# A change to a kernel

A Trainium2 kernel in Tile for eight cores. Each change is traced through the code before it is run; then its result is given, and at the end why.

## The inputs

From the reference program:

~~~python
kernel_name = 'mk_cond_resid_d1_seqx_r4_689616'
~~~

The reference program's inputs, by name, type and shape, before any split over the cores:

~~~text
x: bfloat16 [2, 1024, 256]
cond_1024: bfloat16 [2, 256]
L0_cond_w_q: bfloat16 [256, 256]
L0_cond_b_q: bfloat16 [256]
L0_cond_w_k: bfloat16 [256, 256]
L0_cond_b_k: bfloat16 [256]
L0_cond_w_v: bfloat16 [256, 256]
L0_cond_b_v: bfloat16 [256]
L0_cond_w_o: bfloat16 [256, 256]
L0_cond_b_o: bfloat16 [256]
L0_cond_w_f1: bfloat16 [256, 1024]
L0_cond_b_f1: bfloat16 [1024]
L0_cond_w_f2: bfloat16 [1024, 256]
L0_cond_b_f2: bfloat16 [256]
L0_cond_w_ada: bfloat16 [256, 1536]
L0_cond_b_ada: bfloat16 [1536]
~~~

## The kernel

This version passes the check below.

~~~python
import math
import numpy as np
import concourse.bass as bass
import concourse.mybir as mybir
from concourse.libnrt import (
    TRN2_NUM_CORES_PER_NODE,
    PhysicalAddress,
    get_dma_mask_from_physical,
    logical_to_physical_core_id,
)
from concourse.kernels.custom_comms.operand import DstId, remote_transfer
AF = mybir.ActivationFunctionType
OP = mybir.AluOpType
AX = mybir.AxisListType
BF = mybir.dt.bfloat16
F32 = mybir.dt.float32
NODE = TRN2_NUM_CORES_PER_NODE
D, H, HD, FF = 256, 16, 16, 1024
P = 128
EPS = 1e-7
MAXT = float(np.float32(1.0 - 1e-5))
A = float(np.arctanh(np.float64(MAXT)))
LNA2 = 2.0 * math.log(A)
def _beta(a, b):
    return math.exp(math.lgamma(a) + math.lgamma(b) - math.lgamma(a + b))
C = _beta(HD / 2, 0.5) / _beta(D / 2, 0.5)
LNC = math.log(C)
TINY = 1e-18
VW = HD + 1
KW = 2 * 128
KVW = KW + H * VW
ZMIN, ZMAX = 1e-25, 1e30
def input_shard_spec():
    return {
        "x": ("core_a", ("core_b", "hbm"), None),
        "cond_1024": ("core_a", None),
    }
def _engines(ps, pd, taken, n):
    free = get_dma_mask_from_physical(ps, pd) & ~taken
    mine = [e for e in range(16) if free >> e & 1][:n]
    assert len(mine) == n
    return sum(1 << e for e in mine)
def kernel(tc, ins, outs):
    nc = tc.nc
    V, S, G, T = nc.vector, nc.scalar, nc.gpsimd, nc.tensor
    x_d = ins["x"]
    cond_d = ins["cond_1024"]
    w = lambda n: ins["L0_cond_" + n]
    out_d = outs[0]
    from contextlib import ExitStack
    ctx = ExitStack()
    with ctx:
        cp = ctx.enter_context(tc.tile_pool(name="const", bufs=1))
        wp = ctx.enter_context(tc.tile_pool(name="work", bufs=2))
        pp = ctx.enter_context(tc.tile_pool(name="probs", bufs=3))
        ps_s = ctx.enter_context(tc.tile_pool(name="ps_s", bufs=2, space=bass.MemoryType.PSUM))
        ps_o = ctx.enter_context(tc.tile_pool(name="ps_o", bufs=1, space=bass.MemoryType.PSUM))
        ps_m = ctx.enter_context(tc.tile_pool(name="ps_m", bufs=2, space=bass.MemoryType.PSUM))
        S.preload_act_table_set("natural_log_exp_and_others")
        xt = cp.tile([P, 2, D], BF, name="xt")
        nc.sync.dma_start(out=xt[:], in_=x_d[0].rearrange("(t p) d -> p t d", p=P))
        wada = cp.tile([P, 2, 6 * D], BF, name="wada")
        wada_v = w("w_ada").rearrange("(k p) n -> p k n", p=P)
        nc.sync.dma_start(out=wada[:, :, 0:512], in_=wada_v[:, :, 0:512])
        condT = cp.tile([P, 2], BF, name="condT")
        S.dma_start(out=condT[:], in_=cond_d.rearrange("o (k p) -> p (o k)", p=P))
        bada_r = cp.tile([1, 6 * D], BF, name="bada_r")
        S.dma_start(out=bada_r[:], in_=w("b_ada").rearrange("(o n) -> o n", o=1))
        wkqv = cp.tile([P, 2, 3 * D], BF, name="wkqv")
        rows4 = cp.tile([4, 3 * D], BF, name="rows4")
        for i, n in enumerate("kqv"):
            nc.sync.dma_start(out=rows4[2:4, i * D : (i + 1) * D], in_=w("b_" + n).rearrange("(o n) -> o n", o=1).broadcast_to([2, D]))
        for i, n in enumerate("kqv"):
            nc.sync.dma_start(out=wkqv[:, :, i * D : (i + 1) * D], in_=w("w_" + n).rearrange("(k p) n -> p k n", p=P))
        wf1 = cp.tile([P, 2, FF], BF, name="wf1")
        nc.sync.dma_start(out=wf1[:], in_=w("w_f1").rearrange("(k p) n -> p k n", p=P))
        comb = cp.tile([P, 8, 512], BF, name="comb")
        nc.sync.dma_start(out=comb[:, :, 0:D], in_=w("w_f2").rearrange("(k p) n -> p k n", p=P))
        nc.sync.dma_start(out=wada[:, :, 512:1536], in_=wada_v[:, :, 512:1536])
        wo2 = cp.tile([P, 2, 512], BF, name="wo2")
        nc.sync.dma_start(out=wo2[:, :, 0:D], in_=w("w_o").rearrange("(k p) n -> p k n", p=P))
        bf1_r = cp.tile([1, FF], BF, name="bf1_r")
        nc.sync.dma_start(out=bf1_r[:], in_=w("b_f1").rearrange("(o n) -> o n", o=1))
        bo2 = cp.tile([P, 2, D], BF, name="bo2")
        nc.sync.dma_start(out=bo2[:, 0], in_=w("b_o").rearrange("(o n) -> o n", o=1).broadcast_to([P, D]))
        bf2 = cp.tile([P, 2, D], BF, name="bf2")
        nc.sync.dma_start(out=bf2[:, 0], in_=w("b_f2").rearrange("(o n) -> o n", o=1).broadcast_to([P, D]))
        ones = cp.tile([P, P], BF, name="ones")
        V.memset(ones[:], 1.0)
        ident = cp.tile([P, P], BF, name="ident")
        hmask = cp.tile([P, 8, P], BF, name="hmask")
        G.memset(ident[:], 1.0)
        V.memset(hmask[:], 1.0)
        G.affine_select(out=ident[:], in_=ident[:], compare_op=OP.is_equal, fill=0.0, base=0,
                        pattern=[[-1, P]], channel_multiplier=1)
        G.affine_select(out=hmask[:], in_=hmask[:], compare_op=OP.is_ge, fill=0.0, base=0,
                        pattern=[[-HD, 8], [0, P]], channel_multiplier=1)
        G.affine_select(out=hmask[:], in_=hmask[:], compare_op=OP.is_ge, fill=0.0, base=HD - 1,
                        pattern=[[HD, 8], [0, P]], channel_multiplier=-1)
        gath = [cp.tile([P, 8, D], BF, name=f"gath{t}") for t in range(2)]
        for t in range(2):
            G.memset(gath[t][:], 0.0)
        sh4 = cp.tile([P, 2, 2], BF, name="sh4")
        recv = [cp.tile([P, 3, KVW], BF, name=f"recv{t}") for t in range(2)]
        kv = [cp.tile([P, KVW], BF, name=f"kv{t}") for t in range(2)]
        for t in range(2):
            V.memset(kv[t][:, KW:KVW].rearrange("p (h e) -> p h e", h=H)[:, :, HD:VW], 1.0)
        def chunk(c):
            return kv[c][:] if c < 2 else recv[(c - 2) // 3][:, (c - 2) % 3]
        def kT(c):
            return chunk(c)[:, 0:KW].rearrange("p (h n) -> p h n", h=2)
        def vv(c):
            return chunk(c)[:, KW:KVW].rearrange("p (h e) -> p h e", h=H)
        def small(name, shape):
            return wp.tile([P] + shape, F32, name=name)
        def act(out, in_, func, scale=1.0, bias=0.0, **kw):
            return S.activation(out, in_, func, bias=bias, scale=scale, **kw)
        tt, ts, stt = V.tensor_tensor, V.tensor_scalar, V.scalar_tensor_tensor
        def dot(in0, in1, accum, name, scale=1.0):
            j = wp.tile([P, D], F32, name=name)
            V.tensor_tensor_reduce(out=j[:], in0=in0, in1=in1, scale=scale, scalar=0.0, op0=OP.mult, op1=OP.add, accum_out=accum)
        def norm2(in_, accum, name, eng):
            if eng is S:
                j = wp.tile([P, D], F32, name=name)
                act(j[:], in_, AF.Square, accum_out=accum)
            else:
                dot(in_, in_, accum, name)
        with tc.collective(replica_groups=[list(range(8))], shared_outs=[recv[0][:], recv[1][:], gath[0][:], gath[1][:]], sems=4) as cc:
            sem_kv, sem_y = cc.sems[0:2], cc.sems[2:4]
            manual = tc.manual_schedule(engines={mybir.EngineType.PE, mybir.EngineType.Activation, mybir.EngineType.DVE, mybir.EngineType.Pool})
            manual.__enter__()
            def spin(n):
                warm = ps_s.tile([P, P], F32, name="s")
                for i in range(n):
                    T.matmul(warm[:], lhsT=ones[:], rhs=ones[:], start=True, stop=True)
            spin(34)
            wk = {}
            comb_ps = []
            def wf1_transposes(b):
                if b == 0:
                    comb_ps.append(ps_s.tile([P, 8, 2, P], BF, name="s"))
                for i in range(4 * b, 4 * b + 4):
                    for h in range(2):
                        T.transpose(comb_ps[0][:, i, h, :], wf1[:, h, i * P : (i + 1) * P], ident[:])
            def wf1_copy(i, eng):
                (V.tensor_copy if eng is V else S.copy)(comb[:, i : i + 2, D:512], comb_ps[0][:, i : i + 2].rearrange("p i h n -> p i (h n)"))
            W = wk["W"] = cp.tile([P, 2, 512], BF, name="W12G")
            pgs = []
            def w12g(h, cs):
                if cs[0] == 0:
                    pgs.append(ps_m.tile([P, 512], F32, name="pm"))
                for c in cs:
                    T.matmul(pgs[h][:], lhsT=comb[:, c, D + h * P : D + (h + 1) * P], rhs=comb[:, c, :], start=(c == 0), stop=(c == 7))
            bn = cp.tile([P, 2, 6], F32, name="bn1")
            mv = cp.tile([P, 2, 2], F32, name="mv1")
            x2 = cp.tile([P, 2], F32, name="x2")
            xc = cp.tile([P, 2, D], BF, name="xc")
            sm = small("lna", [12, 2])
            lnx, n1, d, L1, L2, e, vr, lnv, m1, lnM, w_, l2 = (sm[:, i, :] for i in range(12))
            rw = cp.tile([P, 2, 2], F32, name="rw")
            v_, si = rw[:, :, 0], rw[:, :, 1]
            for t in range(2):
                norm2(xt[:, t, :], x2[:, t : t + 1], "jx", S)
                V.bn_stats(out=bn[:, t, :], in_=xt[:, t, :])
            for t in range(2):
                V.bn_aggr(out=mv[:, t, :], in_=bn[:, t, :])
                ts(xc[:, t, :], xt[:, t, :], mv[:, t, 0:1], None, op0=OP.subtract)
            act(lnx, x2[:], AF.Ln, bias=TINY)
            act(n1, lnx, AF.Exp, scale=0.5)
            ts(d, n1, EPS, MAXT, op0=OP.max, op1=OP.min)
            act(L1, d, AF.Ln, scale=1.0, bias=1.0)
            act(L2, d, AF.Ln, scale=-1.0, bias=1.0)
            pT = ps_m.tile([P, 2, 2 * P], BF, name="pm")
            for t in range(2):
                for h in range(2):
                    T.transpose(pT[:, h, t * P : (t + 1) * P], xc[:, t, h * P : (h + 1) * P], ident[:])
            spin(9)
            pa = ps_m.tile([P, 4], F32, name="pm")
            for j in (2, 3, 0, 1):
                for k in range(2):
                    T.matmul(pa[:, j : j + 1], lhsT=wada[:, k, j * P : (j + 1) * P], rhs=condT[:, k : k + 1], start=(k == 0), stop=False, skip_group_check=True)
                T.matmul(pa[:, j : j + 1], lhsT=bada_r[0:1, j * P : (j + 1) * P], rhs=ones[0:1, 0:1], start=False, stop=True, skip_group_check=True)
            sc1 = cp.tile([P, 2], F32, name="sc1")
            sh2c = cp.tile([P, 2], BF, name="sh2c")
            shsq = cp.tile([P, 2], BF, name="shsq")
            xcT = cp.tile([P, 2, 2 * P], BF, name="xcT")
            sqT = cp.tile([P, 2, 2 * P], BF, name="sqT")
            tt(out=L1, in0=L1, in1=L2, op=OP.subtract)
            V.reciprocal(L2, L1)
            ts(sc1[:], pa[:, 2:4], 1.0, None, op0=OP.add)
            stt(out=e, in0=n1, scalar=EPS, in1=L2, op0=OP.max, op1=OP.mult)
            V.tensor_copy(sh4[:], pa[:, 0:2].unsqueeze(2).broadcast_to([P, 2, 2]))
            stt(out=vr, in0=e, scalar=4e-6, in1=e, op0=OP.mult, op1=OP.mult)
            ts(xcT[:, 0, :], pT[:, 0, :], sc1[:, 0:1], None, op0=OP.mult)
            ts(xcT[:, 1, :], pT[:, 1, :], sc1[:, 1:2], None, op0=OP.mult)
            tt(out=vr, in0=vr, in1=mv[:, :, 1], op=OP.add)
            act(lnv, vr, AF.Ln)
            act(v_, lnv, AF.Exp, scale=0.5)
            tt(out=shsq[:], in0=sh4[:, :, 0], in1=sh4[:, :, 0], op=OP.mult)
            ts(sh2c[:], sh4[:, :, 0], 2.0, None, op0=OP.mult)
            tt(out=sqT[:], in0=xcT[:], in1=xcT[:], op=OP.mult)
            pr4 = ps_s.tile([2, 2, 512], F32, name="s")
            def shift_rows(i, a, b):
                for k in range(2):
                    T.matmul(pr4[:, i, 0 : b - a], lhsT=sh4[:, k, :], rhs=wkqv[:, k, a:b], start=(k == 0), stop=(k == 1))
                S.copy(rows4[0:2, a:b], pr4[:, i, 0 : b - a])
            shift_rows(0, 0, 512)
            pn = ps_m.tile([P, 5], F32, name="pm")
            for h in range(2):
                T.matmul(pn[:, 4:5], lhsT=ones[:], rhs=shsq[:, h : h + 1], start=(h == 0), stop=(h == 1))
            for t in range(2):
                for h in range(2):
                    T.matmul(pn[:, t : t + 1], lhsT=xcT[:, h, t * P : (t + 1) * P], rhs=sh2c[:, h : h + 1], start=(h == 0), stop=(h == 1))
            for t in range(2):
                for h in range(2):
                    T.matmul(pn[:, 2 + t : 3 + t], lhsT=sqT[:, h, t * P : (t + 1) * P], rhs=ones[:, 0:1], start=(h == 0), stop=(h == 1))
            shift_rows(1, 512, 768)
            pKQ = [ps_o.tile([P, 512], F32, name=f"O{t}") for t in range(2)]
            pV = ps_s.tile([P, 2, D], F32, name="s")
            pys = [(pKQ[0][:], 0, 0, 512), (pV[:, 0], 0, 512, 768), (pKQ[1][:], 1, 0, 512), (pV[:, 1], 1, 512, 768)]
            for i, (o, t, a, b) in enumerate(pys):
                for k in range(2):
                    T.matmul(o, lhsT=xcT[:, k, t * P : (t + 1) * P], rhs=wkqv[:, k, a:b], start=(k == 0 and i != 3), stop=False, skip_group_check=True)
            wf1_transposes(0)
            s12 = cp.tile([P, 5], F32, name="s12")
            V.tensor_copy(s12[:], pn[:])
            stt(out=m1, in0=v_, scalar=s12[:, 4:5], in1=s12[:, 0:2], op0=OP.mult, op1=OP.add)
            tt(out=m1, in0=m1, in1=v_, op=OP.mult)
            tt(out=m1, in0=m1, in1=s12[:, 2:4], op=OP.add)
            act(lnM, m1, AF.Ln, bias=TINY)
            stt(out=l2, in0=lnM, scalar=-LNA2, in1=lnv, op0=OP.add, op1=OP.max)
            act(si, l2, AF.Exp, scale=0.5)
            hl = cp.tile([P, 2, 2, 2], BF, name="hl")
            V.tensor_copy(hl[:, :, :, 0], rw[:])
            tt(out=hl[:, :, :, 1], in0=rw[:], in1=hl[:, :, :, 0], op=OP.subtract)
            prT = ps_m.tile([4, 2, P], BF, name="pm")
            for t in range(2):
                T.transpose(prT[:, t, :], hl[:, t].rearrange("p a b -> p (a b)"), ident[:])
            wf1_copy(0, S)
            wf1_transposes(1)
            wf1_copy(2, S)
            rowsT = cp.tile([4, 2, P], BF, name="rowsT")
            V.tensor_copy(rowsT[:], prT[:])
            ts(l2, l2, -2.0 * LNC, None, op0=OP.add)
            wf1_copy(4, V)
            wf1_copy(6, V)
            for o, t, a, b in pys:
                T.matmul(o, lhsT=rowsT[:, t, :], rhs=rows4[:, a:b], start=False, stop=True, skip_group_check=True)
            def exchange(t):
                for arm in tc.SwitchCoreId([mybir.EngineType.Pool], n=NODE):
                    ps = arm.pa.phys
                    taken, transfers = 0, []
                    for d in (1, 2, 3):
                        pd = ps ^ d
                        e = _engines(ps, pd, taken, 5)
                        taken |= e
                        pa_ = PhysicalAddress.from_phys(pd)
                        transfers.append(remote_transfer(dst_ids=[DstId(rid=pa_.rid, pnc=pa_.pnc)], dma_engine_mask=e,
                                                         remote_sem=sem_kv[t].sem, src=kv[t][:], dst=recv[t][:, d - 1, :]))
                    cc.remote_dma_fused(transfers)
                cc.wait_inc(sem_kv[t], 15, acquire=[recv[t][:]])
            qm = [cp.tile([P, 2, 8, P], BF, name=f"qm{t}") for t in range(2)]
            qT = [cp.tile([P, 2, P], BF, name=f"qT{t}") for t in range(2)]
            v_f32 = cp.tile([P, 2, D], F32, name="v_f32")
            groups = [(0, [(pKQ[0][:], 2)]), (0, [(pV[:, 0], 1)]), (1, [(pKQ[1][:, 0:D], 1), (pV[:, 1], 1)]), (1, [(pKQ[1][:, D:512], 1)])]
            hv = []
            for g, n in enumerate((2, 1, 2, 1)):
                hv.append((cp.tile([P, n * D], BF, name=f"sq{g}"), cp.tile([P, n, H], F32, name=f"hs{g}"),
                           cp.tile([P, n], F32, name=f"tot{g}"), cp.tile([P, n, H], F32, name=f"f{g}")))
            def h_sq(g):
                o = 0
                for ap, n in groups[g][1]:
                    act(hv[g][0][:, o : o + n * D], ap, AF.Square)
                    o += n * D
            def h_red(g, a, n):
                sq, hs, tot, f = hv[g]
                V.tensor_reduce(out=hs[:, a : a + n].rearrange("p a h -> p (a h)"), in_=sq[:, a * D : (a + n) * D].rearrange("p (g e) -> p g e", e=HD), axis=AX.X, op=OP.add)
            def h_tree(g, a):
                sq, hs, tot, f = hv[g]
                v = sq[:, a * D : (a + 1) * D].rearrange("p (g e) -> p g e", e=HD)
                for n in (8, 4, 2, 1):
                    b = hs[:, a].unsqueeze(2) if n == 1 else cp.tile([P, H, n], F32, name=f"tree{g}{n}")[:]
                    G.tensor_tensor(out=b, in0=v[:, :, 0:n], in1=v[:, :, n : 2 * n], op=OP.add)
                    v = b
            def h_tot(g):
                sq, hs, tot, f = hv[g]
                V.tensor_reduce(out=tot[:], in_=hs[:], axis=AX.X, op=OP.add)
            def h_ln(g):
                sq, hs, tot, f = hv[g]
                act(hs[:], hs[:], AF.Ln, scale=1.0 / (A * A), bias=TINY)
                act(tot[:], tot[:], AF.Ln, scale=1.0 / (A * A * C * C), bias=TINY)
            def h_max(g):
                sq, hs, tot, f = hv[g]
                t, n = groups[g][0], tot.shape[1]
                stt(out=hs[:], in0=hs[:], scalar=l2[:, t : t + 1], in1=tot[:].unsqueeze(2).broadcast_to([P, n, H]), op0=OP.max, op1=OP.max)
            def h_exp(g):
                sq, hs, tot, f = hv[g]
                act(f[:], hs[:], AF.Exp, scale=-0.5)
            def h_mul(eng, out, src, g, a):
                eng.tensor_tensor(out=out, in0=src.rearrange("p (h e) -> p h e", h=H), in1=hv[g][3][:, a, :].unsqueeze(2).broadcast_to([P, H, HD]), op=OP.mult)
            kq = [cp.tile([P, 2, H, HD], BF, name=f"kq{t}") for t in range(2)]
            def h_tr(t, a, pq=None):
                if pq is None:
                    pq = ps_m.tile([P, 2, P], BF, name="pm")[:]
                for h in range(2):
                    T.transpose(pq[:, h, :], kq[t][:, a].rearrange("p h e -> p (h e)")[:, h * P : (h + 1) * P], ident[:])
                return pq
            def mask(eng, t, hg):
                half, h0 = hg // 2, (hg % 2) * 4
                eng.tensor_tensor(out=qm[t][:, half, h0 : h0 + 4], in0=qT[t][:, half].unsqueeze(1).broadcast_to([P, 4, P]), in1=hmask[:, h0 : h0 + 4], op=OP.mult)
            h_sq(0)
            h_red(0, 0, 2)
            h_tot(0)
            h_sq(1)
            h_tree(1, 0)
            h_ln(0)
            w12g(0, range(8))
            h_max(0)
            S.copy(v_f32[:, 0], pV[:, 0])
            h_exp(0)
            h_tot(1)
            h_ln(1)
            h_mul(V, kq[0][:, 1], pKQ[0][:, D:512], 0, 1)
            h_max(1)
            h_exp(1)
            h_mul(V, kq[0][:, 0], pKQ[0][:, 0:D], 0, 0)
            h_sq(2)
            h_mul(G, vv(0)[:, :, 0:HD], v_f32[:, 0], 1, 0)
            S.copy(v_f32[:, 1], pV[:, 1])
            pqk = ps_s.tile([P, 2, 2, 512], BF, name="s")
            pq = h_tr(0, 1, pqk[:, 0, :, 0:P])
            pk = h_tr(0, 0, pqk[:, 1, :, 0:P])
            w12g(1, range(8))
            S.copy(qT[0][:], pq)
            S.copy(kT(0), pk)
            mask(V, 0, 0)
            mask(V, 0, 1)
            h_tree(2, 1)
            exchange(0)
            h_red(2, 0, 1)
            h_tot(2)
            h_ln(2)
            S.copy(W[:, 0, :], pgs[0][:])
            mask(V, 0, 2)
            mask(V, 0, 3)
            h_max(2)
            h_exp(2)
            h_mul(G, vv(1)[:, :, 0:HD], v_f32[:, 1], 2, 1)
            h_mul(V, kq[1][:, 0], pKQ[1][:, 0:D], 2, 0)
            V.tensor_copy(W[:, 1, :], pgs[1][:])
            O = [None, None]
            def scores(t, c, half):
                sp = ps_s.tile([P, 2, 512], F32, name="s")
                for j in range(2):
                    T.matmul(sp[:, j, :], lhsT=kT(c)[:, half, :], rhs=qm[t][:, half, 4 * j : 4 * j + 4, :].rearrange("p h q -> p (h q)"), start=True, stop=True)
                return sp
            def probs(sp):
                pt = pp.tile([P, 2, 4, P], BF, name="pt")
                act(pt[:].rearrange("p c h q -> p c (h q)"), sp[:], AF.Exp, scale=0.25)
                return pt
            def values(t, c, half, pt):
                if O[t] is None:
                    O[t] = ps_o.tile([P, H * VW], F32, name=f"O{t}")
                for hh in range(8):
                    hd = half * 8 + hh
                    T.matmul(O[t][:, hd * VW : (hd + 1) * VW], lhsT=pt[:, hh // 4, hh % 4, :], rhs=vv(c)[:, hd, :],
                             start=(c == 0 and hd == 0), stop=(c == 7), skip_group_check=True)
            def second_half():
                pk = h_tr(1, 0)
                V.tensor_copy(kT(1), pk)
                exchange(1)
                yield
                h_sq(3)
                h_red(3, 0, 1)
                h_tot(3)
                yield
                h_ln(3)
                h_max(3)
                yield
                h_exp(3)
                h_mul(V, kq[1][:, 1], pKQ[1][:, D:512], 3, 0)
                pq = h_tr(1, 1)
                V.tensor_copy(qT[1][:], pq)
                yield
                for hg in range(4):
                    mask(V, 1, hg)
            def weights():
                def spread(src, n, name):
                    o = cp.tile([P, n, P], BF, name=name)
                    G.tensor_copy(o[:], src.unsqueeze(2).broadcast_to([P, n, P]))
                    return o
                condB = spread(condT[:], 2, "condB")
                def adaB(c0, name, bias=0.0):
                    pb = ps_m.tile([P, D], F32, name="pm")
                    for k in range(2):
                        T.matmul(pb[:], lhsT=condB[:, k, :], rhs=wada[:, k, c0 : c0 + D], start=(k == 0), stop=False)
                    T.matmul(pb[:], lhsT=ones[0:1, :], rhs=bada_r[0:1, c0 : c0 + D], start=False, stop=True)
                    o = cp.tile([P, D], BF, name=name)
                    ts(o[:], pb[:], bias, None, op0=OP.add)
                    return o
                gaB = adaB(512, "gaB")
                yield
                wk["scB"] = adaB(1024, "scB", 1.0)
                yield
                wk["gmB"] = gmB = adaB(1280, "gmB")
                yield
                G.tensor_tensor(out=wo2[:, :, D:512], in0=wo2[:, :, 0:D], in1=gaB[:].unsqueeze(1).broadcast_to([P, 2, D]), op=OP.mult)
                G.tensor_tensor(out=bo2[:, 1], in0=bo2[:, 0], in1=gaB[:], op=OP.mult)
                G.tensor_tensor(out=bf2[:, 1], in0=bf2[:, 0], in1=gmB[:], op=OP.mult)
                pc = ps_m.tile([P, 16], F32, name="pm")
                for h in range(2):
                    cs = slice(768 + h * P, 768 + (h + 1) * P)
                    for k in range(2):
                        T.matmul(pc[:, h : h + 1], lhsT=wada[:, k, cs], rhs=condT[:, k : k + 1], start=(k == 0), stop=False, skip_group_check=True)
                    T.matmul(pc[:, h : h + 1], lhsT=bada_r[0:1, cs], rhs=ones[0:1, 0:1], start=False, stop=True, skip_group_check=True)
                for c in range(8):
                    T.matmul(pc[:, 2 + c : 3 + c], lhsT=bf1_r[0:1, c * P : (c + 1) * P], rhs=ones[0:1, 0:1], start=True, stop=True, skip_group_check=True)
                cols = cp.tile([P, 10], BF, name="cols")
                V.tensor_copy(cols[:], pc[:, 0:10])
                shc, b1c = cols[:, 0:2], cols[:, 2:10]
                yield
                shB = spread(shc, 2, "shB")
                pb = ps_m.tile([P, 2], F32, name="pm")
                for h in range(2):
                    for c in range(8):
                        T.matmul(pb[:, h : h + 1], lhsT=comb[:, c, h * P : (h + 1) * P], rhs=cols[:, 2 + c : 3 + c], start=(c == 0), stop=(c == 7), skip_group_check=True)
                yield
                b1f = cp.tile([P, 2], F32, name="b1f")
                V.tensor_copy(b1f[:], pb[:])
                b1h = cp.tile([P, 2, 2], BF, name="b1h")
                V.tensor_copy(b1h[:, 0], b1f[:])
                tt(out=b1h[:, 1], in0=b1f[:], in1=b1h[:, 0], op=OP.subtract)
                b1B = spread(b1h[:].rearrange("p a b -> p (a b)"), 4, "b1B")
                yield
                yield
                yield
                b1W = wk["b1W"] = cp.tile([P, D], F32, name="b1W")
                pb = ps_m.tile([P, D], F32, name="pm")
                for h in range(2):
                    for a in range(2):
                        T.matmul(pb[:, h * P : (h + 1) * P], lhsT=b1B[:, 2 * a + h, :], rhs=ident[:], start=(a == 0), stop=(a == 1), skip_group_check=True)
                V.tensor_copy(b1W[:], pb[:])
                yield
                shW = wk["shW"] = cp.tile([P, D], F32, name="shW")
                pb = ps_m.tile([P, D], F32, name="pm")
                for k in range(2):
                    T.matmul(pb[:], lhsT=shB[:, k, :], rhs=W[:, k, 0:D], start=(k == 0), stop=(k == 1))
                V.tensor_copy(shW[:], pb[:])
                yield
                pv = ps_m.tile([P, 2, 2], F32, name="pm")
                for h in range(2):
                    for k in range(2):
                        T.matmul(pv[:, h, 0:1], lhsT=W[:, k, D + h * P : D + (h + 1) * P], rhs=cols[:, k : k + 1], start=(k == 0), stop=(k == 1), skip_group_check=True)
                    for c in range(8):
                        T.matmul(pv[:, h, 1:2], lhsT=comb[:, c, D + h * P : D + (h + 1) * P], rhs=cols[:, 2 + c : 3 + c], start=(c == 0), stop=(c == 7), skip_group_check=True)
                Wx = wk["Wx"] = cp.tile([P, 2, 3], BF, name="Wx")
                ts(Wx[:, :, 0], shc, 2.0, None, op0=OP.mult)
                ts(Wx[:, :, 1:3], pv[:], 2.0, None, op0=OP.mult)
                kr = cp.tile([P, 2, 3], F32, name="kr")
                tt(out=kr[:], in0=Wx[:], in1=shc.unsqueeze(2).broadcast_to([P, 2, 3]), op=OP.mult)
                krb = cp.tile([P, 4], BF, name="krb")
                krf = cp.tile([P, 4], F32, name="krf")
                tt(out=krf[:, 0:3], in0=kr[:, 0, :], in1=kr[:, 1, :], op=OP.add)
                j8 = cp.tile([P, 8], F32, name="j8")
                V.tensor_tensor_reduce(out=j8[:], in0=b1c, in1=b1c, scale=1.0, scalar=0.0, op0=OP.mult, op1=OP.add, accum_out=krf[:, 3:4])
                V.tensor_copy(krb[:], krf[:])
                yield
                pk = ps_m.tile([P, 4], F32, name="pm")
                T.matmul(pk[:], lhsT=ones[:], rhs=krb[:], start=True, stop=True)
                kc = wk["kc"] = cp.tile([P, 4], F32, name="kc")
                ts(kc[:, 0:2], pk[:, 0:2], 0.5, None, op0=OP.mult)
                V.tensor_copy(kc[:, 2:4], pk[:, 2:4])
            halves = cp.tile([P, 2], F32, name="halves")
            G.memset(halves[:, 0:1], 0.5)
            G.memset(halves[:, 1:2], -0.5)
            def power(out, in_, p):
                G.tensor_tensor(out=out, in0=in_, in1=halves[:, 0:1] if p > 0 else halves[:, 1:2], op=OP.pow)
            def mobius(z, ss, xu2, x2_, omx2):
                c = lambda i: z[:, i : i + 1]
                act(z[:, 0:2], ss, AF.Ln, bias=TINY)
                stt(out=c(2), in0=c(0), scalar=LNA2, in1=c(1), op0=OP.max, op1=OP.subtract)
                yield 1
                act(c(3), c(2), AF.Exp, scale=-0.5, bias=LNA2 / 2)
                act(c(5), c(3), AF.Exp, scale=-2.0)
                act(c(4), c(1), AF.Exp, scale=-0.5)
                ts(c(5), c(5), 1.0, None, op0=OP.add)
                V.reciprocal(c(6), c(5))
                ts(c(7), c(6), 2.0, -1.0, op0=OP.mult, op1=OP.add)
                tt(out=c(8), in0=c(7), in1=c(4), op=OP.mult)
                tt(out=c(9), in0=c(7), in1=c(7), op=OP.mult)
                ts(c(10), c(8), xu2, 1.0, op0=OP.mult, op1=OP.add)
                tt(out=c(13), in0=c(8), in1=omx2, op=OP.mult)
                tt(out=c(12), in0=c(10), in1=c(9), op=OP.add)
                stt(out=c(11), in0=c(9), scalar=x2_, in1=c(10), op0=OP.mult, op1=OP.add)
                return [c(12), c(13), c(11), c(14), c(9)]
            zok = cp.tile([P, 2, H], BF, name="zok")
            def z_check(t):
                Z = O[t][:].rearrange("p (h e) -> p h e", h=H)[:, :, HD]
                zc = small("zc", [H])
                ts(zc[:], Z, ZMIN, ZMAX, op0=OP.max, op1=OP.min)
                tt(out=zok[:, t, :], in0=zc[:], in1=Z, op=OP.is_equal)
            def exact_attention(t):
                O[t] = ps_o.tile([P, H * VW], F32, name=f"O{t}")
                for hd in range(H):
                    half, h = hd // 8, hd % 8
                    sp = ps_s.tile([P, 8, P], F32, name="s")
                    for c in range(8):
                        T.matmul(sp[:, c, :], lhsT=qm[t][:, half, h, :], rhs=kT(c)[:, half, :], start=True, stop=True, skip_group_check=True)
                    top = small("top", [2])
                    V.tensor_reduce(out=top[:, 0:1], in_=sp[:].rearrange("p c k -> p (c k)"), axis=AX.X, op=OP.max)
                    ts(top[:, 1:2], top[:, 0:1], -0.25, None, op0=OP.mult)
                    pe = pp.tile([P, 8, P], BF, name="pt")
                    act(pe[:], sp[:], AF.Exp, scale=0.25, bias=top[:, 1:2])
                    pet = ps_m.tile([P, 8, P], BF, name="pm")
                    for c in range(8):
                        T.transpose(pet[:, c, :], pe[:, c, :], ident[:])
                    peT = pp.tile([P, 8, P], BF, name="pt")
                    V.tensor_copy(peT[:], pet[:])
                    for c in range(8):
                        T.matmul(O[t][:, hd * VW : (hd + 1) * VW], lhsT=peT[:, c, :], rhs=vv(c)[:, hd, :],
                                 start=(c == 0 and hd == 0), stop=(c == 7), skip_group_check=True)
            omx = cp.tile([P, 2], F32, name="omx")
            ts(omx[:], x2[:], -1.0, 1.0, op0=OP.mult, op1=OP.add)
            def epilogue(t, check=True):
                last = t == 1
                Q = S if last else V
                X = xt[:, t, :]
                def psum(shape, dt=F32):
                    if last:
                        return ps_s.tile(shape, dt, name="s")
                    return ps_m.tile(shape, dt, name="pm")
                Ov = O[t][:].rearrange("p (h e) -> p h e", h=H)
                hh = small("hh", [5, H])
                rz, ho, lo, fo, f2o = (hh[:, i, :] for i in range(5))
                sqo = wp.tile([P, H, HD], F32, name="sqo")
                act(sqo[:], Ov[:, :, 0:HD], AF.Square)
                V.reciprocal(rz, Ov[:, :, HD])
                if check:
                    z_check(t)
                V.tensor_reduce(out=ho, in_=sqo[:], axis=AX.X, op=OP.add)
                yield 1
                act(lo, ho, AF.Ln, scale=1.0 / (A * A), bias=TINY)
                act(lo, lo, AF.Exp, scale=-0.5)
                tt(out=fo, in0=lo, in1=rz, op=OP.min)
                o = wp.tile([P, H, HD], BF, name="o")
                tt(out=o[:], in0=Ov[:, :, 0:HD], in1=fo.unsqueeze(2).broadcast_to([P, H, HD]), op=OP.mult)
                tt(out=f2o, in0=fo, in1=fo, op=OP.mult)
                so = small("so", [2])
                j16 = wp.tile([P, H], F32, name="j16")
                V.tensor_tensor_reduce(out=j16[:], in0=f2o, in1=ho, scale=1.0 / (A * A), scalar=0.0, op0=OP.mult, op1=OP.add, accum_out=so[:, 0:1])
                ts(so[:, 0:1], so[:, 0:1], C * C, None, op0=OP.max)
                power(so[:, 1:2], so[:, 0:1], -0.5)
                yield 1
                ov = o[:].rearrange("p h e -> p (h e)")
                po = psum([P, 2, P], BF)
                for h in range(2):
                    T.transpose(po[:, h, :], ov[:, h * P : (h + 1) * P], ident[:])
                oT = wp.tile([P, 2, P], BF, name="oT")
                V.tensor_copy(oT[:], po[:])
                yield 1
                pw = psum([P, 512])
                for k in range(2):
                    T.matmul(pw[:], lhsT=oT[:, k, :], rhs=wo2[:, k, :], start=(k == 0), stop=(k == 1))
                ss = small("ssa", [3])
                u = wp.tile([P, D], F32, name="u")
                stt(out=u[:], in0=pw[:, D:512], scalar=so[:, 1:2], in1=bo2[:, 1], op0=OP.mult, op1=OP.add)
                yo = wp.tile([P, D], F32, name="yo")
                stt(out=yo[:], in0=pw[:, 0:D], scalar=so[:, 1:2], in1=bo2[:, 0], op0=OP.mult, op1=OP.add)
                norm2(u[:], ss[:, 1:2], "j1", Q)
                norm2(yo[:], ss[:, 0:1], "j2", Q)
                dot(X, u[:], ss[:, 2:3], "j3", 2.0)
                yield 3
                z = small("za", [16])
                al, be, den, rec, y2 = yield from mobius(z, ss[:, 0:2], ss[:, 2:3], x2[:, t : t + 1], omx[:, t : t + 1])
                g = small("lnb", [24])
                c = lambda i: g[:, i : i + 1]
                num = wp.tile([P, D], F32, name="num")
                if last:
                    act(num[:], X, AF.Identity, scale=al)
                ts(den, den, EPS, None, op0=OP.max)
                ts(c(0), y2, -1.0, 1.0, op0=OP.mult, op1=OP.add)
                V.reciprocal(rec, den)
                tt(out=c(0), in0=c(0), in1=omx[:, t : t + 1], op=OP.mult)
                ts(c(0), c(0), rec, 1.0 - 1e-6, op0=OP.mult, op1=OP.min)
                ts(c(7), c(0), -1.0, 1.0, op0=OP.mult, op1=OP.add)
                power(c(2), c(7), 0.5)
                if not last:
                    ts(num[:], X, al, None, op0=OP.mult)
                stt(out=num[:], in0=u[:], scalar=be, in1=num[:], op0=OP.mult, op1=OP.add)
                st2 = small("bn2", [6])
                mv2 = small("mv2", [2])
                ts(c(3), c(2), MAXT, None, op0=OP.min)
                V.bn_stats(out=st2[:], in_=num[:])
                yield 3
                act(c(4), c(3), AF.Ln, scale=1.0, bias=1.0)
                act(c(5), c(3), AF.Ln, scale=-1.0, bias=1.0)
                V.bn_aggr(out=mv2[:], in_=st2[:])
                xs = wp.tile([P, D], BF, name="xs")
                tt(out=c(2), in0=c(2), in1=den, op=OP.mult)
                stt(out=xs[:], in0=num[:], scalar=mv2[:, 0:1], in1=wk["scB"][:], op0=OP.subtract, op1=OP.mult)
                tt(out=c(4), in0=c(4), in1=c(5), op=OP.subtract)
                V.reciprocal(c(5), c(4))
                tt(out=c(6), in0=c(2), in1=c(5), op=OP.mult)
                stt(out=c(8), in0=c(6), scalar=4e-6, in1=c(6), op0=OP.mult, op1=OP.mult)
                tt(out=c(8), in0=c(8), in1=mv2[:, 1:2], op=OP.add)
                power(c(10), c(8), 0.5)
                yield 1
                pm2 = psum([P, 2, P], BF)
                for h in range(2):
                    T.transpose(pm2[:, h, :], xs[:, h * P : (h + 1) * P], ident[:])
                xsT = wp.tile([P, 2, P], BF, name="xsT")
                V.tensor_copy(xsT[:], pm2[:])
                q2 = small("q2", [4])
                norm2(xs[:], q2[:, 0:1], "j1", Q)
                yield 1
                px = ps_m.tile([P, 3], F32, name="pm")
                for k in range(2):
                    T.matmul(px[:], lhsT=xsT[:, k, :], rhs=wk["Wx"][:, k, :], start=(k == 0), stop=(k == 1))
                pf = psum([P, 512])
                for k in range(2):
                    T.matmul(pf[:], lhsT=xsT[:, k, :], rhs=wk["W"][:, k, :], start=(k == 0), stop=(k == 1))
                vi, kc = c(10), wk["kc"]
                stt(out=g[:, 11:13], in0=kc[:, 0:2], scalar=vi, in1=px[:, 0:2], op0=OP.mult, op1=OP.add)
                stt(out=c(15), in0=kc[:, 2:3], scalar=vi, in1=px[:, 2:3], op0=OP.mult, op1=OP.add)
                stt(out=c(11), in0=c(11), scalar=vi, in1=q2[:, 0:1], op0=OP.mult, op1=OP.add)
                stt(out=c(13), in0=c(11), scalar=1.0 / (A * A), in1=c(8), op0=OP.mult, op1=OP.max)
                power(c(14), c(13), 0.5)
                dot(pf[:, D:512], xs[:], q2[:, 1:2], "j2")
                zz = wp.tile([P, D], F32, name="zz")
                stt(out=zz[:], in0=wk["shW"][:], scalar=vi, in1=pf[:, 0:D], op0=OP.mult, op1=OP.add)
                stt(out=c(12), in0=c(12), scalar=vi, in1=q2[:, 1:2], op0=OP.mult, op1=OP.add)
                stt(out=c(16), in0=kc[:, 3:4], scalar=c(14), in1=c(15), op0=OP.mult, op1=OP.add)
                stt(out=c(16), in0=c(16), scalar=c(14), in1=c(12), op0=OP.mult, op1=OP.add)
                stt(out=c(17), in0=c(16), scalar=1.0 / (A * A), in1=c(13), op0=OP.mult, op1=OP.max)
                power(c(18), c(17), -0.5)
                stt(out=zz[:], in0=wk["b1W"][:], scalar=c(14), in1=zz[:], op0=OP.mult, op1=OP.add)
                gz = wp.tile([P, D], F32, name="gz")
                tt(out=gz[:], in0=zz[:], in1=wk["gmB"][:], op=OP.mult)
                ss = small("ssb", [4])
                u2 = wp.tile([P, D], F32, name="u2")
                stt(out=u2[:], in0=gz[:], scalar=c(18), in1=bf2[:, 1], op0=OP.mult, op1=OP.add)
                f2 = wp.tile([P, D], F32, name="f2")
                stt(out=f2[:], in0=zz[:], scalar=c(18), in1=bf2[:, 0], op0=OP.mult, op1=OP.add)
                norm2(u2[:], ss[:, 1:2], "j1", Q)
                norm2(f2[:], ss[:, 0:1], "j2", Q)
                dot(num[:], u2[:], ss[:, 2:3], "j3", 2.0)
                tt(out=ss[:, 3:4], in0=ss[:, 2:3], in1=rec, op=OP.mult)
                yield 5
                z = small("zb", [16])
                al2, be2, den2, rec2, _ = yield from mobius(z, ss[:, 0:2], ss[:, 3:4], c(7), c(0))
                tt(out=al2, in0=al2, in1=rec, op=OP.mult)
                nn = wp.tile([P, D], F32, name="nn")
                if last:
                    act(nn[:], num[:], AF.Identity, scale=al2)
                else:
                    ts(nn[:], num[:], al2, None, op0=OP.mult)
                ts(den2, den2, EPS, None, op0=OP.max)
                V.reciprocal(rec2, den2)
                stt(out=nn[:], in0=u2[:], scalar=be2, in1=nn[:], op0=OP.mult, op1=OP.add)
                stt(out=gath[t][:, 0, :], in0=nn[:], scalar=rec2, in1=X, op0=OP.mult, op1=OP.add)
            def send(t):
                for arm in tc.SwitchCoreId([mybir.EngineType.Pool], n=2 * NODE):
                    rank = arm.logical % 8
                    ps = arm.pa.phys
                    pd = logical_to_physical_core_id(arm.logical - rank, arm.node_id_4, trn_type="TRN2")
                    if rank:
                        pa_ = PhysicalAddress.from_phys(pd)
                        cc.remote_dma_fused([remote_transfer(dst_ids=[DstId(rid=pa_.rid, pnc=pa_.pnc)],
                                                             dma_engine_mask=_engines(ps, pd, 0, 8),
                                                             remote_sem=sem_y[t].sem, src=gath[t][:, 0], dst=gath[t][:, rank])])
                    else:
                        cc.wait_inc(sem_y[t], 7 * 8, acquire=[gath[t][:]])
                ov = out_d.rearrange("b (r t p) d -> p (b r) t d", t=2, p=P)
                nc.sync.dma_start(out=ov[:, :, t], in_=gath[t][:])
            import itertools
            steps = [(t, c, half) for t in range(2) for c in range(8) for half in range(2)]
            side = [itertools.chain(second_half(), weights()), epilogue(0)]
            nxt = scores(*steps[0])
            next(side[0])
            hold, prev = 0, None
            for i, st in enumerate(steps):
                cur, nxt = nxt, scores(*steps[i + 1]) if i + 1 < len(steps) else None
                pt = probs(cur)
                if prev:
                    values(*prev)
                prev = (*st, pt)
                next(side[0], None)
                if i >= 17:
                    if hold == 0:
                        hold = next(side[1], 99)
                    hold -= 1
            values(*prev)
            manual.__exit__(None, None, None)
            for _ in side[1]:
                pass
            for _ in epilogue(1):
                pass
            pz = ps_m.tile([1, 2 * H], F32, name="pm")
            T.matmul(pz[:], lhsT=ones[:, 0:1], rhs=zok[:].rearrange("p t h -> p (t h)"), start=True, stop=True)
            zn = cp.tile([1, 2], F32, name="zn")
            V.tensor_reduce(out=zn[:, 0:1], in_=pz[:], axis=AX.X, op=OP.add)
            zbad = cp.tile([1, 1], mybir.dt.int32, name="zbad")
            ts(zbad[:], zn[:, 0:1], float(P * 2 * H), None, op0=OP.not_equal)
            bad = nc.values_load(zbad[0:1, 0:1], min_val=0, max_val=1)
            with tc.If(bad != 0, preferred_fallthrough_block=False):
                for t in range(2):
                    exact_attention(t)
                for t in range(2):
                    for _ in epilogue(t, False):
                        pass
            send(0)
            send(1)
~~~

## The check

Each version is built for the chip and then run in the instruction-level simulator with its race detector on. The run must end, and the outputs must be finite and agree with the reference within bounds. A version can fail by a data race, a semaphore race, a deadlock, NaN or inf, wrong values, a read of memory that it has not written, or a refusal by the build. The simulator fills memory that was never written with NaN and refuses most reads of bytes that still belong to an earlier tile. Tile gives a tile its slot at its first write; tiles of one tag take their slots in the order in which the code first writes them, while other ready work may be reordered; a deadlock over slots is found when the kernel is built.

## Change 1, to the kernel above

~~~diff
--- before.py
+++ after.py
@@ -174,12 +174,12 @@
             for t in range(2):
                 for h in range(2):
                     T.transpose(pT[:, h, t * P : (t + 1) * P], xc[:, t, h * P : (h + 1) * P], ident[:])
-            spin(9)
             pa = ps_m.tile([P, 4], F32, name="pm")
             for j in (2, 3, 0, 1):
                 for k in range(2):
                     T.matmul(pa[:, j : j + 1], lhsT=wada[:, k, j * P : (j + 1) * P], rhs=condT[:, k : k + 1], start=(k == 0), stop=False, skip_group_check=True)
                 T.matmul(pa[:, j : j + 1], lhsT=bada_r[0:1, j * P : (j + 1) * P], rhs=ones[0:1, 0:1], start=False, stop=True, skip_group_check=True)
+            spin(20)
             sc1 = cp.tile([P, 2], F32, name="sc1")
             sh2c = cp.tile([P, 2], BF, name="sh2c")
             shsq = cp.tile([P, 2], BF, name="shsq")
@@ -267,10 +267,11 @@
             for g, n in enumerate((2, 1, 2, 1)):
                 hv.append((cp.tile([P, n * D], BF, name=f"sq{g}"), cp.tile([P, n, H], F32, name=f"hs{g}"),
                            cp.tile([P, n], F32, name=f"tot{g}"), cp.tile([P, n, H], F32, name=f"f{g}")))
-            def h_sq(g):
+            def h_sq(g, i=None):
                 o = 0
-                for ap, n in groups[g][1]:
-                    act(hv[g][0][:, o : o + n * D], ap, AF.Square)
+                for j, (ap, n) in enumerate(groups[g][1]):
+                    if i is None or i == j:
+                        act(hv[g][0][:, o : o + n * D], ap, AF.Square)
                     o += n * D
             def h_red(g, a, n):
                 sq, hs, tot, f = hv[g]
@@ -322,32 +323,30 @@
             h_ln(1)
             h_mul(V, kq[0][:, 1], pKQ[0][:, D:512], 0, 1)
             h_max(1)
+            h_sq(2, 0)
             h_exp(1)
             h_mul(V, kq[0][:, 0], pKQ[0][:, 0:D], 0, 0)
-            h_sq(2)
+            h_sq(2, 1)
+            h_red(2, 0, 2)
             h_mul(G, vv(0)[:, :, 0:HD], v_f32[:, 0], 1, 0)
-            S.copy(v_f32[:, 1], pV[:, 1])
+            w12g(1, range(4))
             pqk = ps_s.tile([P, 2, 2, 512], BF, name="s")
             pq = h_tr(0, 1, pqk[:, 0, :, 0:P])
             pk = h_tr(0, 0, pqk[:, 1, :, 0:P])
-            w12g(1, range(8))
+            h_tot(2)
             S.copy(qT[0][:], pq)
             S.copy(kT(0), pk)
             mask(V, 0, 0)
             mask(V, 0, 1)
-            h_tree(2, 1)
+            h_ln(2)
+            S.copy(v_f32[:, 1], pV[:, 1])
+            h_max(2)
             exchange(0)
-            h_red(2, 0, 1)
-            h_tot(2)
-            h_ln(2)
-            S.copy(W[:, 0, :], pgs[0][:])
             mask(V, 0, 2)
             mask(V, 0, 3)
-            h_max(2)
             h_exp(2)
             h_mul(G, vv(1)[:, :, 0:HD], v_f32[:, 1], 2, 1)
             h_mul(V, kq[1][:, 0], pKQ[1][:, 0:D], 2, 0)
-            V.tensor_copy(W[:, 1, :], pgs[1][:])
             O = [None, None]
             def scores(t, c, half):
                 sp = ps_s.tile([P, 2, 512], F32, name="s")
@@ -366,16 +365,21 @@
                     T.matmul(O[t][:, hd * VW : (hd + 1) * VW], lhsT=pt[:, hh // 4, hh % 4, :], rhs=vv(c)[:, hd, :],
                              start=(c == 0 and hd == 0), stop=(c == 7), skip_group_check=True)
             def second_half():
+                V.tensor_copy(W[:, 0, :], pgs[0][:])
+                yield
                 pk = h_tr(1, 0)
                 V.tensor_copy(kT(1), pk)
                 exchange(1)
                 yield
+                w12g(1, range(4, 6))
                 h_sq(3)
                 h_red(3, 0, 1)
                 h_tot(3)
                 yield
+                w12g(1, range(6, 8))
                 h_ln(3)
                 h_max(3)
+                V.tensor_copy(W[:, 1, :], pgs[1][:])
                 yield
                 h_exp(3)
                 h_mul(V, kq[1][:, 1], pKQ[1][:, D:512], 3, 0)
~~~

### Trace

**Step 1. The hunks in order.**
- `spin(9)` goes, and `spin(20)` comes after the `pa` matmuls. This touches one `ps_s` tile of tag "s" and PE order.
- `h_sq(g, i=None)` can now square a single source of a group.
- `h_sq(2)` is split around `h_exp(1)`. `h_red(2, 0, 2)` replaces `h_tree(2, 1)` plus `h_red(2, 0, 1)`.
- `S.copy(v_f32[:, 1], pV[:, 1])` moves below `pqk` and its two copies.
- `w12g(1, range(8))` splits into `range(4)` before `pqk`, then `range(4, 6)` and `range(6, 8)` in `second_half`.
- `h_tot(2)`, `h_ln(2)` and `h_max(2)` move up.
- Both `W` copies move into `second_half`. The first is now on V, and one `yield` is added.

**Step 2. The spin.** Tag "s" has two slots, each sized by `comb_ps`: 8·2·128·2 = 4096 bytes, or two banks. The first writes still run spin, spin, `pr4`, `pV`, `comb_ps`, `pqk`, scores. The `pm` order is still `pT`, `pa`, `pn`, `prT`. The `pa` matmuls need only `wada[:, :, 0:512]`, `condT`, `bada_r` and `ones`, none of which depends on the spin. Nobody reads `warm`, and each of its matmuls has `start=True`. Only the PE wait changes.

**Step 3. Does `h_sq(2, i)` write the right columns?** Group 2 is `[(pKQ[1][:, 0:D], 1), (pV[:, 1], 1)]`. With i=0, j=0 writes `sq2[0:256]` and j=1 is skipped. With i=1, j=0 is skipped but `o += n * D` still runs, so j=1 writes `sq2[256:512]`. That offset line stands outside the `if`, so both halves are filled. Calls without `i` behave as before.

**Step 4. `h_red(2, 0, 2)`.** The input is `sq[:, 0:512]` seen as 32 groups of 16, and the output is `hs[:, 0:2]` flattened to 32 F32 values. Both `hs` columns are therefore written before `h_tot(2)`, which now follows on the same engine, with Tile supplying the wait. Source and destination are in SBUF and the sum is F32. The tree summed in F32 as well, so only rounding differs. `h_ln(2)` overwrites `hs` and `tot` after `h_tot(2)` has read `hs`. `h_max(2)` follows `h_ln(2)`, and `h_exp(2)` follows `h_max(2)`. `f2` is written before both of its multiplies.

**Step 5. Can the in-order queues form a cycle?** The four engines are under `manual_schedule`, so each issues in code order.
- ACT: `h_sq(2,0)`, `h_exp(1)`, `h_sq(2,1)`, qT copy, kT copy, `h_ln(2)`, v_f32 copy, `h_exp(2)`.
- DVE: `h_max(1)`, kq[0] multiply, `h_red(2)`, `h_tot(2)`, masks 0 and 1, `h_max(2)`, masks 2 and 3, kq[1] multiply.
- PE: `w12g(1)` c=0..3, then four transposes.

DVE's `h_red` waits on ACT's `h_sq(2,1)`, which needs only the older `pV`. The qT copy waits on PE, which waits on DVE's multiplies. The masks wait on qT. `h_ln(2)` waits on `h_tot(2)`, which precedes the masks. Every arrow points back in code order, so data dependences alone make no cycle.

**Step 6. Does a slot wait close one at `pqk`?** The last read of `pV` now stands behind the qT copy on ACT, and that copy needs `pqk`. If `pqk` had to take the slot of `pV`, PE would wait for ACT and ACT for PE. The live "s" tiles there are `pV` and `comb_ps`. The last reader of `comb_ps` is `wf1_copy(6, V)`, far earlier on DVE. Tile allocates from a pool of free slots, and a tile is released after all its accessors, so `pqk` takes the slot of `comb_ps`. A strict rotation would choose `pV`, but free-pool allocation is not a rotation. The first `scores` then needs a second slot, that of `pV`, whose last readers `h_sq(2,1)` and the v_f32 copy are both emitted before it. No cycle closes, though this is a narrow place.

**Step 7. Tag "pm" with `pgs[1]` held longer.** Two slots hold `pgs[0]` and `pgs[1]`. `h_tr(1, 0)` needs one of them. The pre-loop `next(side[0])` now emits `V.tensor_copy(W[:, 0, :], pgs[0][:])`, which frees the slot of `pgs[0]`. `h_tr(1, 0)` comes at i=0, after it. At i=1 `range(4, 6)` and at i=2 `range(6, 8)` finish `pgs[1]`, and the W copy frees it. `h_tr(1, 1)` comes at i=3, when `kT(1)` has also been copied out. No request stands before the release it needs.

**Step 8. The split accumulation in `pgs[1]`.** `cs[0] == 0` holds only for `range(4)`, so one tile is appended. `start` is set at c=0 and `stop` at c=7, so c=4..7 accumulate. Could a matmul between them clear its bits? The Trainium skill's PSUM page says `first_mm` clears the written-bits over the 2 KiB bank of its own output. `pgs[1]` is 512 F32, one full bank, and live tiles never share a bank. The intervening `pqk`, scores, `O[0]` and `h_tr(1, 0)` lie elsewhere. Neither `comb` nor the accumulator is overwritten in between. The sum is intact.

**Step 9. The shifted side generator.**
- i=0: after `scores(steps[1])` = (0,0,1), the side step writes `kT(1)`, then `exchange(1)`.
- i=1: `scores(steps[2])` = (0,1,0) reads `kT(1)`, just written. This is the tightest trip.
- i=4: the masks of `qm[1]` and `gaB`. Then `scB` at 5, `gmB` at 6, `cols` at 7, `shB` at 8, `b1B` at 9, empty trips at 10 and 11, `b1W` at 12, `shW` at 13, `Wx` at 14 and `kc` at 15.
- i=15: `scores(steps[16])` reads `qm[1]`, written at 4.
- i=17: the epilogue begins, with every `wk` entry set.
- i=31: `scores` is not called and the side is exhausted.

`W` is complete at i=2, before its reads at 13 and 14.

**Step 10. Exchange and late readers.** `kv[0]` is full before `exchange(0)`: `kT(0)` by ACT, `vv(0)` by Pool and the ones by memset. `v_f32[:, 1]` is written before Pool's `vv(1)` multiply, which precedes `exchange(1)`. `recv[1]` is first read by `scores(0,5,0)` at i=9, after its acquire at i=0. Each core sends before its `wait_inc` of 15 = 3·5, so peers do not block one another. `pKQ[1]` is last read at i=3, and `O[1]` first written at i=17.

**Step 11. Operands.** DVE copies PSUM to SBUF for `W[:, 0]`, a legal direction with one PSUM input. Pool gains no PSUM operand. Same-bank accesses by two engines, such as ACT and DVE on `pKQ[1]`, are serialised by Tile.

**Step 12. Weighing.** No certain fault was found. The riskiest new access is the late read `S.copy(v_f32[:, 1], pV[:, 1])` behind `pqk`; the free slot left by `wf1_copy(6, V)` closes it. If that allocation were a rotation, a build-time deadlock would come first. The forecast is a pass.

Verdict before the run: it passes the check (chance of passing: 80 in 100).

### Result

The version passed the check.

## Why change 1 passed

A near version deadlocked:

~~~text
concourse.bass_interp.DeadlockException: Deadlock detected!
Tile pm_580 (needed by I-581, InstMatmult from kernel.py::307) is waiting for a slot of tag 'pm' (without tag= or offset=, a tile's tag is its name) of pool 'ps_m' (bufs=2); all of that tag's slots are held by pm_389, pm_412.
If the tiles on a line above must be live at the same time, raise bufs= for their tag or give some of them another tag.
Core 0, ins I-582, InstMatmult from kernel.py::307 deadlocked waiting for instruction I-581, InstMatmult from kernel.py::307 to start in instruction I-582
[cut]
~~~

From that version to this one:

~~~diff
--- before.py
+++ after.py
@@ -366,9 +366,9 @@
                              start=(c == 0 and hd == 0), stop=(c == 7), skip_group_check=True)
             def second_half():
+                V.tensor_copy(W[:, 0, :], pgs[0][:])
                 yield
                 pk = h_tr(1, 0)
                 V.tensor_copy(kT(1), pk)
                 exchange(1)
-                V.tensor_copy(W[:, 0, :], pgs[0][:])
                 yield
                 w12g(1, range(4, 6))
~~~

The easiest place to break is tag `pm` of `ps_m`, `bufs=2`, when `h_tr(1, 0)` needs a tile at loop trip 0. Until the first `W` copy has run, both slots are held: by `pgs[0]`, and by `pgs[1]`, which is only half accumulated because `range(4, 6)` and `range(6, 8)` come at trips 1 and 2.

The line that keeps it right is `V.tensor_copy(W[:, 0, :], pgs[0][:])` as the first statement of `second_half`. The pre-loop `next(side[0])` issues it ahead of the transposes, and it is the last read of `pgs[0]`.

The near version puts that copy after `V.tensor_copy(kT(1), pk)`. DVE keeps code order under `manual_schedule`, so the kT copy waits for the transposes, the transposes wait for a slot, and the release of `pgs[0]` waits behind the kT copy. The other slot cannot open either, since the rest of `w12g(1)` stands later on PE. The message fits: `pm_580` waits while `pm_389` and `pm_412` hold both slots. The message names no variables, but its line 307 is the transpose in `h_tr`, and `pgs[0]` and `pgs[1]` are the two `pm` tiles first written just before the `pk` of `h_tr(1, 0)`.

The deciding rule, from the code and the message: a slot's releasing read must not stand, in a fixed engine order, behind work that needs that slot. The kernel before the change made both `W` copies before `second_half`.

On a chip. No chip run of this version is shown, and a pass in the simulator leaves that open.

The trace in hindsight. Step 7 decided it: it counted two `pm` slots, named `pgs[0]` and `pgs[1]` as their holders, and placed the `W` copy before `h_tr(1, 0)`. The near version's deadlock is the fault that step excluded.

No conclusion that the forecast rests on proved to be false, but two reasons were loose. Step 6 says that the first `scores` needs the slot of `pV`; the last reader of `pqk`, the kT copy, stands before the `v_f32` copy on ACT, so the slot of `pqk` opens earlier and could serve as well. Step 10 argues from the sends standing before `wait_inc`; by default `wait_inc` only declares the count and holds no engine, and it is this core's later accesses of `recv[t]` that wait for it.

Step 6 rested on how Tile picks a slot. Strict rotation would have given `pqk` the slot of `pV`, whose `v_f32` copy stands behind the qT copy on ACT, and the build would have deadlocked. The pass settles that doubt for this code. Step 12 ranked that place as the riskiest, while the run that failed did so at `pm`.

To carry over. When an accumulation is split so that its PSUM tile lives across later allocations of the same tag, list the holders of each slot at every new first write. Check that the last read of one holder comes earlier in its engine's fixed order than anything that waits for the new tile.
